# A change to a kernel

A Trainium2 kernel in raw Bass. Each change is traced through the code before it is run; then its result is given, and at the end why.

## The inputs

From the reference program:

~~~python
kernel_name = 'mk_gnn_ffn_d2_gnn_r32_20dd61'
~~~

The reference program's inputs, by name, type and shape:

~~~text
x: float32 [3125, 256]
src: int32 [53125]
dst: int32 [53125]
edge_attr_4: float32 [53125, 4]
edge_attr_8: float32 [53125, 8]
node_vec1: float32 [3125, 1]
L0_gnn_eps: float32 [1]
L0_gnn_W1: float32 [256, 512]
L0_gnn_b1: float32 [512]
L0_gnn_W2: float32 [512, 256]
L0_gnn_b2: float32 [256]
L0_gnn_gamma: float32 [256]
L0_gnn_beta: float32 [256]
L0_ffn_gate_w: float32 [256, 16]
L0_ffn_gate_b: float32 [16]
L0_ffn_w1: float32 [16, 256, 512]
L0_ffn_b1: float32 [16, 512]
L0_ffn_w2: float32 [16, 512, 256]
L0_ffn_b2: float32 [16, 256]
L0_ffn_gamma: float32 [256]
L0_ffn_beta: float32 [256]
L1_gnn_sc_w0: float32 [64, 64]
L1_gnn_sc_w1: float32 [64, 64]
L1_gnn_lin1_w0: float32 [64, 64]
L1_gnn_lin1_w1: float32 [64, 64]
L1_gnn_fc_w1: float32 [8, 64]
L1_gnn_fc_w2: float32 [64, 256]
L1_gnn_lin2_w00: float32 [64, 64]
L1_gnn_lin2_w01: float32 [64, 64]
L1_gnn_lin2_w10: float32 [64, 64]
L1_gnn_lin2_w11: float32 [64, 64]
L1_ffn_W1: float32 [256, 1024]
L1_ffn_b1: float32 [1024]
L1_ffn_Wg: float32 [1024, 8]
L1_ffn_bg: float32 [8]
L1_ffn_Wd: float32 [8, 1024, 256]
L1_ffn_bd: float32 [8, 256]
~~~

## The kernel

This version passes the check below. Parts that the changes do not touch are left out, as marked.

~~~python
from contextlib import ExitStack
import math
import concourse.bass as bass
from concourse import mybir
N, D = 3125, 256
E = 53125
P = 125
T = N // P
G = 5
NG = T // G
W = G * P
CUTS = [(0, 313), (313, W)]
# ... lines 13 to 19 left out
SLOTS = 8
NEB = -(-NEB // SLOTS) * SLOTS
TOK = 128
EPS = 1e-5
# ... lines 24 to 30 left out
F32, BF16, I32, U32 = mybir.dt.float32, mybir.dt.bfloat16, mybir.dt.int32, mybir.dt.uint32
ALU, ACT, AX = mybir.AluOpType, mybir.ActivationFunctionType, mybir.AxisListType
ds = bass.ds
# ... lines 34 to 37 left out
class Phase:
    spent = []
    def __init__(self, nc, name):
        self.nc, self.name, self.ctx, self.taken = nc, name, ExitStack(), []
# ... lines 42 to 51 left out
    def sb(self, name, shape, dt=F32):
        return self.ctx.enter_context(self.nc.sbuf_tensor(f"{self.name}_{name}", shape, dt))
    def ps(self, name, shape, dt=F32):
        return self.ctx.enter_context(self.nc.psum_tensor(f"{self.name}_ps_{name}", shape, dt))
    def sem(self, name):
        self.taken.append(self.nc.alloc_semaphore(f"{self.name}_{name}"))
        return self.taken[-1]
    def sems(self, name, n):
        return [self.sem(f"{name}{j}") for j in range(n)]
def load_inputs(nc, k):
    with Phase(nc, "load") as ph:
        rows = ph.sb("rows", [VEC_ROWS, 128])
        iota_i = ph.sb("iota_i", [128, N], I32)
        ps_cols = ph.ps("cols", [128, 128])
        loaded, zeroed, made = ph.sem("loaded"), ph.sem("zeroed"), ph.sem("made")
        cols_ready, copied = ph.sem("cols_ready"), ph.sem("copied")
# ... lines 68 to 70 left out
        def _(sp):
# ... lines 72 to 76 left out
            def vec(row, a):
                n = a.shape[-1] // 128 if len(a.shape) == 1 else a.shape[0] * a.shape[1] // 128
                src = a.rearrange("(r c) -> r c", c=128) if len(a.shape) == 1 else a.rearrange("e (r c) -> (e r) c", c=128)
                load(rows[row:row + n, :], src)
# ... lines 81 to 86 left out
            load(k.x_sb[0:P, :, :], k.x.rearrange("(t p) d -> p t d", p=P))
            load(k.gate_b[:, :], k.L0_ffn_gate_b.partition_broadcast(128))
            load(k.bg[:, :], k.L1_ffn_bg.partition_broadcast(128))
# ... lines 90 to 96 left out
        def _(pool):
            pool.memset(k.ident[:, :], 0.0).then_inc(zeroed, 1)
# ... lines 99 to 102 left out
            pool.iota(iota_i[:, :], pattern=[[1, N]], base=0, channel_multiplier=0).then_inc(made, 1)
            pool.wait_ge(zeroed, 3)
            pool.affine_select(out=k.ident[:, :], in_=k.ident[:, :], compare_op=ALU.not_equal, fill=1.0, base=0,
                               pattern=[[-1, 128]], channel_multiplier=1).then_inc(made, 1)
            pool.affine_select(out=k.below[:, :], in_=k.below[:, :], compare_op=ALU.is_gt, fill=0.0, base=-OFF,
                               pattern=[[1, VALS]], channel_multiplier=-1).then_inc(made, 1)
            pool.affine_select(out=k.tri[:, :], in_=k.tri[:, :], compare_op=ALU.is_gt, fill=0.0, base=0,
                               pattern=[[1, 128]], channel_multiplier=-1).then_inc(made, 1)
        @block.tensor
        def _(pe):
            pe.wait_ge(loaded, count)
            pe.wait_ge(made, 6)
# ... lines 115 to 120 stand in the diff
            dve.tensor_copy(k.iota[:, :], iota_i[:, :]).then_inc(copied, 1)
            dve.wait_ge(loaded, count)
# ... lines 123 to 128 stand in the diff
        self.std, self.rstd = ph.sb("ln_std", [128, G]), ph.sb("ln_rstd", [128, G])
        self.stats_done, self.mv_done = ph.sem("ln_stats_done"), ph.sem("ln_mv_done")
        self.std_done, self.rstd_done = ph.sem("ln_std_done"), ph.sem("ln_rstd_done")
        self.out_done, self.gate = ph.sem("ln_out_done"), ph.sem("ln_gate")
def ln_vector(dve, ln, i, source, target):
    for j in range(G):
        dve.bn_stats(ln.stats[0:P, j, :], source(j)).then_inc(ln.stats_done, 1)
    dve.wait_ge(ln.stats_done, i * G + G)
    pass_on(dve, ln.gate)
    for j in range(G):
        dve.bn_aggr(ln.mv[0:P, j, :], ln.stats[0:P, j, :]).then_inc(ln.mv_done, 1)
    dve.wait_ge(ln.std_done, i + 1)
    dve.wait_ge(ln.mv_done, i * G + G)
    dve.reciprocal(ln.rstd[0:P, :], ln.std[0:P, :]).then_inc(ln.rstd_done, 1)
    dve.wait_ge(ln.rstd_done, i + 1)
    for j in range(G):
        dve.tensor_scalar(target(j), source(j), ln.mv[0:P, j, 0:1], ln.rstd[0:P, j:j + 1],
                          ALU.subtract, ALU.mult).then_inc(ln.out_done, 1)
def ln_scalar(act, k, ln, i):
    act.wait_ge(ln.mv_done, i * G + G)
# ... lines 149 to 173 stand in the diff
            return held.enter_context(nc.sbuf_tensor(f"edges_{name}", shape, dt))
        e = Kept()
        e.rec = sb("rec", [128, EC, REC])
        e.onehot = sb("onehot", [128, ER, T, EG], BF16)
        e.cum = sb("cum", [128, ER + 1, T * EG], BF16)
        e.base = sb("base", [128, T * EG])
        e.unsorted = sb("unsorted", [128, 1], I32)
        count_edges(nc, k, e)
        place_edges(nc, k, e)
def count_edges(nc, k, e):
    BG = T * EG
    chunks = [(c, min(128, BG - c)) for c in range(0, BG, 128)]
    with Phase(nc, "count") as ph:
# ... lines 187 to 193 left out
        ps_tot = ph.ps("tot", [128, len(chunks)])
        ps_base = ph.ps("base", [128, BG])
        ps_falls = ph.ps("falls", [128, 1])
        dst_in, next_in, other_in = ph.sem("dst_in"), ph.sem("next_in"), ph.sem("other_in")
        step = ph.sem("step")
# ... lines 199 to 210 left out
        def _(act):
# ... lines 212 to 215 left out
            act.activation(e.rec[0:P, :, 0:8], ea8[0:P, :, :], ACT.Copy).then_inc(fields, 1)
            act.activation(e.rec[0:P, :, 8:12], ea4[0:P, :, :], ACT.Copy).then_inc(fields, 1)
# ... lines 218 to 235 left out
        def _(dve):
            done = [0]
            def chain(ins):
                done[0] += 1
                ins.then_inc(step, 1)
                dve.wait_ge(step, done[0])
# ... lines 242 to 271 left out
def place_edges(nc, k, e):
    BG = T * EG
    with Phase(nc, "place") as ph:
# ... lines 275 to 286 left out
        step, rank_step = ph.sem("step"), ph.sem("rank_step")
        rank_ready, rank_read, staged = ph.sem("rank_ready"), ph.sem("rank_read"), ph.sem("staged")
        scattered = ph.sems("scattered", G)
        tail_made, stored, tail_stored, gate = ph.sem("tail_made"), ph.sem("stored"), ph.sem("tail_stored"), ph.sem("gate")
# ... lines 291 to 328 left out
        def _(dve):
# ... lines 330 to 351 left out
            done = [0]
            def chain(ins):
                done[0] += 1
                ins.then_inc(step, 1)
                dve.wait_ge(step, done[0])
# ... lines 357 to 384 left out
def row(buf, at, lo=0, hi=None, parts=P):
    return buf[0:parts, ds(at, 1), lo:hi].rearrange("p o d -> p (o d)")
def node_ids(k, tile):
    return k.iota[:, ds(tile * P, P)].unsqueeze(1).to_broadcast([128, 2, P])
def sum_neighbours(nc, k):
    with Phase(nc, "sum") as ph:
        rec = [ph.sb(f"rec{s}", [128, 2, REC]) for s in range(SLOTS)]
        got = [[ph.sb(f"got{s}{u}", [128, D]) for u in range(2)] for s in range(SLOTS)]
        onehot = [ph.sb(f"onehot{s}", [128, 2, P]) for s in range(SLOTS)]
# ... lines 394 to 396 left out
        masked, gate = ph.sem("masked"), ph.sem("gate")
# ... lines 398 to 455 left out
def gin_mlp(nc, k):
    HID = 512
    HC = HID // 128
    with Phase(nc, "gin") as ph:
# ... lines 460 to 462 left out
        hid = ph.sb("hid", [128, HC, W])
        h2 = ph.sb("h2", [128, 2, NG, W])
        stats = ph.sb("stats", [128, 2, 2 * NG, 6])
        mv, std, rstd = ph.sb("mv", [128, 2, 2]), ph.sb("std", [128, 2]), ph.sb("rstd", [128, 2])
        scale, shift = ph.sb("scale", [128, 2]), ph.sb("shift", [128, 2])
        bn = ph.sb("bn", [128, 2, W])
        ps_t = [ph.ps(f"t{s}", [128, 2, 128]) for s in range(2)]
        ps_h = [ph.ps(f"h{s}", [128, 512]) for s in range(4)]
        w_in = ph.sem("w_in")
        h_made, turned, kept = ph.sem("h_made"), ph.sem("turned"), ph.sem("kept")
        hid_sum, hid_made, out_sum, out_made = ph.sem("hid_sum"), ph.sem("hid_made"), ph.sem("out_sum"), ph.sem("out_made")
        step, bn_std = ph.sem("step"), ph.sem("bn_std")
        bn_made, bn_turned, x_made, gate = ph.sem("bn_made"), ph.sem("bn_turned"), ph.sem("x_made"), ph.sem("gate")
# ... lines 476 to 481 left out
        def _(dve):
# ... lines 483 to 495 left out
            done = [4 * NG]
            def chain(ins):
                done[0] += 1
                ins.then_inc(step, 1)
                dve.wait_ge(step, done[0])
# ... lines 501 to 520 left out
        def _(act):
            with act.Fori(0, NG) as i:
# ... lines 523 to 527 left out
                for c, (a, b) in enumerate(CUTS):
                    for m in range(HC):
# ... lines 530 to 532 left out
                        act.activation(hid[:, m, a:b], ps_h[(c * HC + m) % 4][:, 0:b - a], ACT.Relu,
                                       bias=k.cols[:, GNN_B1 + m:GNN_B1 + m + 1]).then_inc(hid_made, 1)
# ... lines 535 to 582 left out
class Experts:
    def __init__(self, nc, ctx, name, n, picks, hid, own_w1):
        self.name, self.n, self.picks, self.hid, self.own_w1 = name, n, picks, hid, own_w1
        self.cols = T * picks
        self.blocks = (N * picks + n * (TOK - 1)) // TOK
        self.blocks += -self.blocks % 4
        def sb(what, shape, dt=F32):
            return ctx.enter_context(nc.sbuf_tensor(f"{name}_{what}", shape, dt))
        self.onehot = sb("onehot", [128, n, self.cols], BF16)
        self.prob = sb("prob", [128, self.cols])
        self.slot_i = sb("slot_i", [128, self.cols], I32)
        self.block_expert = sb("block_expert", [128, self.blocks], I32)
        self.rows = nc.dram_tensor(f"{name}_rows", [self.blocks * TOK, D], F32, kind="Internal").ap()
        self.results = nc.dram_tensor(f"{name}_results", [self.blocks * TOK, D], F32, kind="Internal").ap()
def pick_slots(nc, k, m):
# ... lines 598 to 601 left out
    with Phase(nc, f"{m.name}_slots") as ph:
# ... lines 603 to 615 left out
        step, zero_made, zero_stored = ph.sem("step"), ph.sem("zero_made"), ph.sem("zero_stored")
# ... lines 617 to 644 left out
        def _(dve):
            done = [0]
            def chain(ins):
                done[0] += 1
                ins.then_inc(step, 1)
                dve.wait_ge(step, done[0])
# ... lines 651 to 688 left out
        staged, gate = ph.sem("staged"), ph.sem("gate")
# ... lines 690 to 714 left out
def run_experts(nc, k, m, w1_dram, w2_dram, bias_row, function):
    HC = m.hid // 128
    S = 4
    with Phase(nc, f"{m.name}_run") as ph:
# ... lines 719 to 723 left out
        hid = [ph.sb(f"hid{b}", [128, HC, TOK]) for b in range(2)]
        res = [ph.sb(f"res{s}", [128, D]) for s in range(S)]
        HB = HC // 4
        ps_t = [ph.ps(f"t{b}", [128, 2, TOK]) for b in range(2)]
        ps_h = [[ph.ps(f"h{b}{c}", [128, 4, TOK]) for c in range(HB)] for b in range(2)]
        ps_r = [ph.ps(f"r{b}", [128, D]) for b in range(2)]
        w1_in, w2_in, rows_in, stored = (ph.sems(x, S) for x in ("w1_in", "w2_in", "rows_in", "stored"))
        turned, kept, hid_sum, hid_made, res_sum, res_made = (
            ph.sem(x) for x in ("turned", "kept", "hid_sum", "hid_made", "res_sum", "res_made"))
        gate = ph.sem("gate")
# ... lines 734 to 756 left out
        def _(pe):
# ... lines 758 to 761 left out
            def hidden(n, i, s, b, banks_used=True):
                pe.wait_ge(kept, n + 1)
                if m.own_w1:
                    landed(w1_in, i, s)
                if banks_used:
                    pe.wait_ge(hid_made, n - 1)
                for c in range(HC):
                    for q in range(2):
                        last = pe.matmul(ps_h[b][c // 4][:, c % 4, :], w1[s % n_w1][:, q, c * 128:(c + 1) * 128],
                                         rows_t[b][:, q, :], start=(q == 0), stop=(q == 1))
                    if c % 4 == 3:
                        last.then_inc(hid_sum, 1)
            def result(n, i, s, b, bank_used=True):
                landed(w2_in, i, s)
                pe.wait_ge(hid_made, n + 1)
# ... lines 777 to 781 left out
            def turn(i, first=False):
                for s in range(S):
# ... lines 784 to 787 left out
                    if not first or s >= 2:
                        pe.wait_ge(kept, n - 1)
                    for q in range(2):
                        last = pe.transpose(ps_t[b][:, q, :], rows[s][:, q * 128:(q + 1) * 128], k.ident[:, :])
                    last.then_inc(turned, 1)
                    if not first or s >= 2:
                        result(n - 2, i, s - 2, b, bank_used=not first)
# ... lines 795 to 797 left out
            hidden(m.blocks - 1, turns - 1, S - 1, 1)
# ... lines 799 to 801 left out
        def _(act):
            def turn(i, first=False):
                for s in range(S):
                    n, b = i * S + s, s % 2
                    e = act.value_load(m.block_expert[0:1, ds(n, 1)], min_val=0, max_val=m.n - 1) if m.own_w1 else 0
                    if not first or s >= 2:
                        act.wait_ge(res_sum, n - 1)
                    for c in range(HC):
                        if c % 4 == 0:
                            act.wait_ge(hid_sum, n * HB + c // 4 + 1)
                            pass_on(act, gate)
                        last = act.activation(hid[b][:, c, :], ps_h[b][c // 4][:, c % 4, :], function,
                                              bias=k.cols[:, ds(bias_row + c + e * HC, 1)] if m.own_w1 else
                                              k.cols[:, bias_row + c:bias_row + c + 1])
                    last.then_inc(hid_made, 1)
# ... lines 817 to 820 left out
        def _(dve):
            def finish(n, i, s, b, slot_used=True):
                dve.wait_ge(res_sum, n + 1)
                if slot_used:
                    dve.wait_ge(stored[s % S], i * 16 - (16 if s < 0 else 0))
                dve.tensor_copy(res[s % S][:, :], ps_r[b][:, :]).then_inc(res_made, 1)
            def turn(i, first=False, second=False):
                for s in range(S):
                    n, b = i * S + s, s % 2
                    dve.wait_ge(turned, n + 1)
                    dve.tensor_copy(rows_t[b][:, :, :], ps_t[b][:, :, :]).then_inc(kept, 1)
# ... lines 832 to 839 left out
        @block.gpsimd
        def _(pool):
            with pool.Fori(0, turns) as i:
                for s in range(S):
                    n = i * S + s
                    pool.wait_ge(res_made, n + 1)
                    pass_on(pool, gate)
# ... lines 847 to 926 stand in the diff
        ln = LayerNorm(ph)
        bias = ph.sb("bias", [m.n, D])
        idx_st = ph.sb("idx_st", [128, G, K], I32)
        got = ph.sb("got", [128, G, K, D])
        mix, mix_w = ph.sb("mix", [128, G, m.n, K]), ph.sb("mix_w", [128, G, m.n])
        mix_t = ph.sb("mix_t", [m.n, G, P])
        z, zn = ph.sb("z", [128, G, D]), ph.sb("zn", [128, G, D])
        ps_m = [ph.ps(f"m{s}", [128, 128]) for s in range(2)]
        ps_b = [ph.ps(f"b{s}", [128, D]) for s in range(2)]
# ... lines 936 to 939 left out
        bias_sum, z_made, zn_made, stored, gate = (ph.sem(x) for x in ("bias_sum", "z_made", "zn_made", "stored", "gate"))
# ... lines 941 to 943 left out
        def _(sp):
            sp.dma_start(bias[:, :], bias_dram).then_inc(bias_in, 16)
            if not norm:
                sp.wait_ge(zn_made, T)
                sp.dma_start(k.out.rearrange("(t p) d -> p t d", p=P), k.x_sb[0:P, :, :]).then_inc(stored, 16)
                sp.wait_ge(stored, 16)
        @block.gpsimd
        def _(pool):
            with pool.Fori(0, NG) as i:
                for j in range(G):
                    pool.wait_ge(idx_made, i * G + j + 1)
                    pass_on(pool, gate)
                    for q in range(K):
                        pool.indirect_dma_start(got[0:P, j, q, :], None, m.results,
                                                bass.IndirectOffsetOnAxis(ap=idx_st[0:P, j, q:q + 1].bitcast(U32), axis=0))\
                            .then_inc(got_in[j], 16)
        @block.vector
        def _(dve):
            with dve.Fori(0, NG) as i:
                for j in range(G):
                    dve.tensor_copy(idx_st[0:P, j, :], m.slot_i[0:P, ds((i * G + j) * K, K)]).then_inc(idx_made, 1)
                for j in range(G):
                    cols = ds((i * G + j) * K, K)
                    dve.tensor_tensor(mix[0:P, j, :, :], m.onehot[0:P, :, cols],
                                      m.prob[0:P, cols].unsqueeze(1).to_broadcast([P, m.n, K]), ALU.mult).then_inc(mix_made, 1)
                dve.wait_ge(mix_made, i * G + G)
                pass_on(dve, gate)
                for j in range(G):
                    dve.tensor_reduce(mix_w[0:P, j, :], mix[0:P, j, :, :], AX.X, ALU.add).then_inc(mixed, 1)
                for j in range(G):
                    base = row(k.xn_sb if norm else k.x_sb, i * G + j)
                    dve.wait_ge(bias_sum, i * G + j + 1)
                    pass_on(dve, gate)
                    dve.tensor_tensor(z[0:P, j, :], ps_b[j % 2][0:P, :], base, ALU.add).then_inc(z_made, 1)
                    dve.wait_ge(got_in[j], (i + 1) * 16 * K)
                    for q in range(K):
                        dve.wait_ge(z_made, (i * G + j) * ZS + q + 1)
                        ins = dve.scalar_tensor_tensor(z[0:P, j, :] if norm or q < K - 1 else base, got[0:P, j, q, :],
                                                       m.prob[0:P, ds((i * G + j) * K + q, 1)], z[0:P, j, :], ALU.mult, ALU.add)
                        ins.then_inc(z_made, 1)
                if norm:
# ... lines 985 to 987 left out
                    dve.wait_ge(ln.out_done, i * G + G)
# ... lines 989 to 994 left out
                    group = k.x_sb[0:P, ds(i * G, G), :]
                    dve.tensor_tensor(group, zn[0:P, :, :], group, ALU.add).then_inc(zn_made, 1)
            if not norm:
                dve.wait_ge(z_made, T * ZS)
                dve.sem_inc(zn_made, T)
# ... lines 1000 to 1009 left out
        def _(pe):
            pe.wait_ge(bias_in, 16)
            pe.sem_inc(mix_kept, 2)
            def tiles(i, first=False):
                for j in range(G):
                    pe.wait_ge(mixed, i * G + j + 1)
                    pe.wait_ge(mix_kept, i * G + j + 1)
                    pe.transpose(ps_m[j % 2][0:m.n, 0:P], mix_w[0:P, j, :], k.ident[0:P, 0:P]).then_inc(mix_turned, 1)
                for j in range(G):
                    pe.wait_ge(mix_kept, i * G + j + 3)
                    if not first or j >= 2:
                        pe.wait_ge(z_made, (i * G + j - 2) * ZS + 1)
                    pe.matmul(ps_b[j % 2][0:P, :], mix_t[:, j, :], bias[:, :], start=True, stop=True).then_inc(bias_sum, 1)
# ... lines 1023 to 1027 left out
def edge_table(nc, k):
    with Phase(nc, "table") as ph:
        ln = LayerNorm(ph)
        raw = ph.sb("raw", [128, 2, 2, 128])
        w = ph.sb("w", [128, 2, 2, 128])
        xs, xq, x_t = ph.sb("xs", [128, G, D]), ph.sb("xq", [128, G, D]), ph.sb("x_t", [128, G, 2, P])
        y = ph.sb("y", [128, G, D])
        ps_t = [ph.ps(f"t{s}", [128, 2, 128]) for s in range(2)]
# ... lines 1036 to 1038 left out
        apart, turned, kept, made, y_made, added = (ph.sem(x) for x in ("apart", "turned", "kept", "made", "y_made", "added"))
        stored, gate = ph.sem("stored"), ph.sem("gate")
# ... lines 1041 to 1073 left out
        def _(act):
            def tiles(i, first=False):
                ln_scalar(act, k, ln, i)
                for j in range(G):
                    act.wait_ge(ln.out_done, i * G + j + 1)
                    act.activation(xq[0:P, j, 0:MUL], xs[0:P, j, 0:MUL], ACT.Copy).then_inc(apart, 1)
                    act.activation(xq[0:P, j, MUL:D].rearrange("p (c u) -> p c u", c=3), vectors_apart(xs[0:P, j, :]), ACT.Copy)\
                       .then_inc(apart, 1)
                for j in range(G):
                    act.wait_ge(turned, i * G + j + 1)
                    act.activation(x_t[:, j, :, :], ps_t[j % 2][:, :, 0:P], ACT.Copy).then_inc(kept, 1)
                for j in range(G):
                    act.wait_ge(made, i * G + j + 1)
                    if not first:
                        act.wait_ge(stored, i * 16)
                    pass_on(act, gate)
                    act.activation(y[0:P, j, :], ps_y[j % 2][0:P, :], ACT.Copy, scale=k.node_a[0:P, ds(i * G + j, 1)])\
                       .then_inc(y_made, 1)
# ... lines 1092 to 1095 left out
        def _(pe):
            pe.wait_ge(w_made, 2)
            pe.sem_inc(kept, 2)
            def tiles(i, first=False):
                for j in range(G):
                    pe.wait_ge(apart, (i * G + j) * 2 + 2)
                    pe.wait_ge(kept, i * G + j + 1)
                    for q in range(2):
                        last = pe.transpose(ps_t[j % 2][:, q, 0:P], xq[0:P, j, q * 128:(q + 1) * 128], k.ident[0:P, 0:P])
                    last.then_inc(turned, 1)
                for j in range(G):
                    pe.wait_ge(kept, i * G + j + 3)
                    if not first or j >= 2:
                        pe.wait_ge(y_made, i * G + j - 1)
                        pe.wait_ge(added, (i * G + j - 1) * 2)
                    for which, ps in enumerate((ps_y, ps_s)):
                        for q in range(2):
                            last = pe.matmul(ps[j % 2][0:P, q * 128:(q + 1) * 128], x_t[:, j, q, :], w[:, which, q, :],
                                             start=True, stop=True)
                    last.then_inc(made, 1)
# ... lines 1116 to 1118 left out
def sum_messages(nc, k):
    with Phase(nc, "msg") as ph:
# ... lines 1121 to 1123 left out
        onehot = [ph.sb(f"onehot{b}", [128, 2, P]) for b in range(2)]
        onehot_ea0 = [ph.sb(f"onehot_ea0{b}", [128, 2, P]) for b in range(2)]
        attr_t = [ph.sb(f"attr_t{b}", [2 * REC, 128]) for b in range(2)]
        hid = [ph.sb(f"hid{b}", [128, 128]) for b in range(2)]
# ... lines 1128 to 1133 left out
        w_in, w_made = ph.sem("w_in"), ph.sem("w_made")
        rec_in, got_in = ph.sems("rec_in", SLOTS), ph.sems("got_in", SLOTS)
        attr_turned, attr_kept, hid_sum, hid_made, w_sum = (
# ... lines 1137 to 1139 left out
        fc1_zero, cleared, gate = ph.sem("fc1_zero"), ph.sem("cleared"), ph.sem("gate")
# ... lines 1141 to 1252 left out
        def _(dve):
# ... lines 1254 to 1267 left out
            def turn(i, first=False):
                tile_before = None if first else tile_of(i * SLOTS - 1)
                for s in range(SLOTS):
# ... lines 1271 to 1290 left out
                    dve.tensor_tensor(m[:, :, 4, :], w[:, :, 2, :], dot[b][:, :, :], ALU.mult).then_inc(msg_made, 1)
# ... lines 1292 to 1298 left out
def update_nodes(nc, k):
    FACTOR = C_X / math.sqrt(20.0) / math.sqrt(2 * MUL)
    with Phase(nc, "update") as ph:
# ... lines 1302 to 1304 left out
        ps_t = [ph.ps(f"t{s}", [128, 4, 128]) for s in range(2)]
        ps_o = [ph.ps(f"o{s}", [128, D]) for s in range(2)]
        raw_zero, raw_in, w_made, staged, turned, kept, made, added, gate = (
            ph.sem(x) for x in ("raw_zero", "raw_in", "w_made", "staged", "turned", "kept", "made", "added", "gate"))
# ... lines 1309 to 1317 left out
        def _(dve):
            dve.memset(raw[:, :, :], 0.0).then_inc(raw_zero, 1)
            dve.wait_ge(raw_in, 128)
            dve.tensor_scalar(w[:, :, :], raw[:, :, :], FACTOR, None, ALU.mult).then_inc(w_made, 1)
            dve.sem_inc(turned, G)
            with dve.Fori(0, NG) as i:
                for j in range(G):
                    dve.wait_ge(turned, i * G + j + 1)
                    pass_on(dve, gate)
                    dve.tensor_copy(tile[0:P, j, :, :].rearrange("p k v -> p (k v)"), row(k.agg, i * G + j)).then_inc(staged, 1)
                for j in range(G):
                    dve.wait_ge(made, i * G + j + 1)
                    pass_on(dve, gate)
                    x, a = row(k.x_sb, i * G + j), k.node_a[0:P, ds(i * G + j, 1)]
                    dve.scalar_tensor_tensor(x[:, 0:MUL], ps_o[j % 2][0:P, 0:MUL], a, x[:, 0:MUL], ALU.mult, ALU.add).then_inc(added, 1)
                    dve.scalar_tensor_tensor(vectors_apart(x), ps_o[j % 2][0:P, MUL:D].rearrange("p (c u) -> p c u", c=3), a,
                                             vectors_apart(x), ALU.mult, ALU.add).then_inc(added, 1)
        @block.scalar
        def _(act):
            with act.Fori(0, NG) as i:
                for j in range(G):
                    act.wait_ge(turned, i * G + j + 1 + G)
                    act.activation(tile_t[:, j, :, :], ps_t[j % 2][:, :, 0:P], ACT.Copy).then_inc(kept, 1)
        @block.tensor
        def _(pe):
            pe.wait_ge(w_made, 1)
            pe.sem_inc(kept, 2)
            def tiles(i, first=False):
                for j in range(G):
                    pe.wait_ge(staged, i * G + j + 1)
                    pe.wait_ge(kept, i * G + j + 1)
                    for q in range(4):
                        last = pe.transpose(ps_t[j % 2][:, q, 0:P], tile[0:P, j, q, :], k.ident[0:P, 0:P])
                    last.then_inc(turned, 1)
                for j in range(G):
                    pe.wait_ge(kept, i * G + j + 3)
                    if not first or j >= 2:
                        pe.wait_ge(added, (i * G + j - 1) * 2)
                    for h in range(2):
                        for q in (h, h + 2):
                            last = pe.matmul(ps_o[j % 2][0:P, h * 128:(h + 1) * 128], tile_t[:, j, q, :], w[:, q, :],
                                             start=(q == h), stop=(q == h + 2))
                    last.then_inc(made, 1)
            tiles(0, first=True)
            with pe.Fori(1, NG) as i:
                tiles(i)
# ... lines 1364 to 1383 stand in the diff
            sp.dma_start(w1[:, :, :], k.L1_ffn_W1.rearrange("(c p) h -> p c h", p=128)).then_inc(w_in, 16)
# ... lines 1385 to 1441 stand in the diff
                        pe.wait_ge(hid_made, i * H2 + c * HC + h + 1)
                        for q in range(2):
# ... lines 1444 to 1454 stand in the diff
          'L1_gnn_lin1_w0', 'L1_gnn_lin1_w1', 'L1_gnn_fc_w1', 'L1_gnn_fc_w2', 'L1_gnn_lin2_w00', 'L1_gnn_lin2_w01',
          'L1_gnn_lin2_w10', 'L1_gnn_lin2_w11', 'L1_ffn_W1', 'L1_ffn_b1', 'L1_ffn_Wg', 'L1_ffn_bg', 'L1_ffn_Wd',
          'L1_ffn_bd']
def build(nc, inputs, out, stop=99):
    k = Kept()
    (k.x, k.src, k.dst, k.edge_attr_4, k.edge_attr_8, k.node_vec1, k.L0_gnn_eps, k.L0_gnn_W1, k.L0_gnn_b1,
     k.L0_gnn_W2, k.L0_gnn_b2, k.L0_gnn_gamma, k.L0_gnn_beta, k.L0_ffn_gate_w, k.L0_ffn_gate_b, k.L0_ffn_w1,
# ... lines 1462 to 1466 left out
    with ExitStack() as ctx:
        def sb(name, shape, dt=F32):
            return ctx.enter_context(nc.sbuf_tensor(name, shape, dt))
        k.x_sb = sb("x_sb", [128, T, D])
        k.xn_sb = sb("xn_sb", [128, T, D])
        k.ident = sb("ident", [128, 128])
# ... lines 1473 to 1476 left out
        k.iota = sb("iota", [128, N])
        k.cols = sb("cols", [128, VEC_ROWS])
        k.gate_b = sb("gate_b", [128, 16])
        k.bg = sb("bg", [128, 8])
# ... lines 1481 to 1483 left out
        k.eps5 = sb("eps5", [128, 1])
        k.node_a = sb("node_a", [128, T])
# ... lines 1486 to 1489 left out
        k.xn_dram = dram("xn_dram", [N, D])
# ... lines 1491 to 1496 left out
        with nc.sbuf_tensor("agg0", [128, T, D], F32) as k.agg:
# ... lines 1498 to 1538 left out
~~~

## The check

Each version is built for the chip and then run in the instruction-level simulator with its race detector on. The run must end, and the outputs must be finite and agree with the reference within bounds. A version can fail by a data race, a semaphore race, a deadlock, NaN or inf, wrong values, a read of memory that it has not written, or a refusal by the build. The simulator fills memory that was never written with NaN and refuses most reads of bytes that still belong to an earlier tile.

## Change 1, to the kernel above

~~~diff
--- before.py
+++ after.py
@@ -115,6 +115,7 @@
             pe.transpose(ps_cols[:, 0:VEC_ROWS], rows[:, :], k.ident[0:VEC_ROWS, 0:VEC_ROWS]).then_inc(cols_ready, 1)
         @block.vector
         def _(dve):
+            dve.memset(k.eps5[:, :], EPS).then_inc(copied, 1)
             dve.wait_ge(cols_ready, 1)
             dve.tensor_copy(k.cols[:, :], ps_cols[:, 0:VEC_ROWS]).then_inc(copied, 1)
             dve.wait_ge(made, 6)
@@ -123,6 +124,31 @@
             dve.tensor_scalar(k.eps[:, :], k.eps[:, :], 1.0, None, ALU.add).then_inc(copied, 1)
 def pass_on(eng, gate):
     eng.sem_inc(gate, 1)
+class RowNorm:
+    def __init__(self, ph):
+        self.stats, self.mv = ph.sb("ln_stats", [128, T, 6]), ph.sb("ln_mv", [128, T, 2])
+        self.std, self.rstd = ph.sb("ln_std", [128, T]), ph.sb("ln_rstd", [128, T])
+        self.stats_done, self.mv_done = ph.sem("ln_stats_done"), ph.sem("ln_mv_done")
+        self.std_done, self.rstd_done = ph.sem("ln_std_done"), ph.sem("ln_rstd_done")
+        self.out_done = ph.sem("ln_out_done")
+def norm_stats(dve, k, ln):
+    with dve.Fori(0, NG) as i:
+        for j in range(G):
+            dve.bn_stats(row(ln.stats, i * G + j), row(k.x_sb, i * G + j)).then_inc(ln.stats_done, 1)
+    dve.wait_ge(ln.stats_done, T)
+    with dve.Fori(0, NG) as i:
+        for j in range(G):
+            dve.bn_aggr(row(ln.mv, i * G + j), row(ln.stats, i * G + j)).then_inc(ln.mv_done, 1)
+    dve.wait_ge(ln.std_done, 1)
+    dve.reciprocal(ln.rstd[0:P, :], ln.std[0:P, :]).then_inc(ln.rstd_done, 1)
+    dve.wait_ge(ln.mv_done, T)
+    dve.wait_ge(ln.rstd_done, 1)
+def norm_root(act, k, ln):
+    act.wait_ge(ln.mv_done, T)
+    act.activation(ln.std[0:P, :], ln.mv[0:P, :, 1], ACT.Sqrt, bias=k.eps5[0:P, 0:1]).then_inc(ln.std_done, 1)
+def norm_tile(dve, k, ln, tile, target):
+    dve.tensor_scalar(target, row(k.x_sb, tile), row(ln.mv, tile, 0, 1), ln.rstd[0:P, ds(tile, 1)],
+                      ALU.subtract, ALU.mult).then_inc(ln.out_done, 1)
 class LayerNorm:
     def __init__(self, ph):
         self.stats, self.mv = ph.sb("ln_stats", [128, G, 6]), ph.sb("ln_mv", [128, G, 2])
@@ -149,25 +175,26 @@
     act.activation(ln.std[0:P, :], ln.mv[0:P, :, 1], ACT.Sqrt, bias=k.eps5[0:P, 0:1]).then_inc(ln.std_done, 1)
 def first_norm(nc, k):
     with Phase(nc, "norm0") as ph:
-        ln = LayerNorm(ph)
-        stored, eps_made = ph.sem("stored"), ph.sem("eps_made")
+        ln = RowNorm(ph)
+        stored, gate = ph.sem("stored"), ph.sem("gate")
         block = ph.ctx.enter_context(nc.Block())
         @block.vector
         def _(dve):
-            dve.memset(k.eps5[:, :], EPS).then_inc(eps_made, 1)
+            norm_stats(dve, k, ln)
             with dve.Fori(0, NG) as i:
-                ln_vector(dve, ln, i, lambda j: k.x_sb[0:P, ds(i * G + j, 1), :].rearrange("p o d -> p (o d)"),
-                          lambda j: k.xn_sb[0:P, ds(i * G + j, 1), :].rearrange("p o d -> p (o d)"))
+                for j in range(G):
+                    norm_tile(dve, k, ln, i * G + j, row(k.xn_sb, i * G + j))
         @block.scalar
         def _(act):
-            act.wait_ge(eps_made, 1)
-            with act.Fori(0, NG) as i:
-                ln_scalar(act, k, ln, i)
+            norm_root(act, k, ln)
         @block.sync
         def _(sp):
-            sp.wait_ge(ln.out_done, T)
-            sp.dma_start(k.xn_dram.rearrange("(t p) d -> p t d", p=P), k.xn_sb[0:P, :, :]).then_inc(stored, 16)
-            sp.wait_ge(stored, 16)
+            with sp.Fori(0, NG) as i:
+                sp.wait_ge(ln.out_done, i * G + G)
+                pass_on(sp, gate)
+                sp.dma_start(k.xn_dram[ds(i * W, W), :].rearrange("(j p) d -> p j d", p=P), k.xn_sb[0:P, ds(i * G, G), :])\
+                  .then_inc(stored, 16)
+            sp.wait_ge(stored, 16 * NG)
 def sort_edges(nc, k):
     with ExitStack() as held:
         def sb(name, shape, dt=F32):
@@ -847,80 +874,114 @@
                     pool.dma_start(m.results[ds(n * TOK, TOK), :], res[s][:, :]).then_inc(stored[s], 16)
             for s in range(S):
                 pool.wait_ge(stored[s], 16 * turns)
+def best_of(dve, chain, logit, best, score, place, onehot, n, iota_down):
+    wide = [P, T, n]
+    chain(dve.tensor_reduce(best, logit, AX.X, ALU.max))
+    chain(dve.tensor_tensor(score, logit, best.unsqueeze(2).to_broadcast(wide), ALU.is_equal))
+    chain(dve.tensor_tensor(score, score, iota_down.unsqueeze(1).to_broadcast(wide), ALU.mult))
+    chain(dve.tensor_reduce(place, score, AX.X, ALU.max))
+    chain(dve.tensor_tensor(onehot, iota_down.unsqueeze(1).to_broadcast(wide), place.unsqueeze(2).to_broadcast(wide), ALU.is_equal))
+def make_iota_down(dve, chain, k, down, n):
+    chain(dve.tensor_scalar(down, k.iota[0:P, 0:n], -1.0, float(n), ALU.mult, ALU.add))
 def route_first(nc, k, m):
     with Phase(nc, "route0") as ph:
-        ln = LayerNorm(ph)
+        ln = RowNorm(ph)
         gw = ph.sb("gw", [128, 2, m.n])
-        xs, x_t = ph.sb("xs", [128, G, D]), ph.sb("x_t", [128, 2, W])
-        logit = ph.sb("logit", [128, G, m.n])
-        top, top_i, top_f = ph.sb("top", [128, G, 8]), ph.sb("top_i", [128, G, 8], U32), ph.sb("top_f", [128, G, 2])
-        diff, ratio, den = ph.sb("diff", [128, G]), ph.sb("ratio", [128, G]), ph.sb("den", [128, G])
-        ps_t = [ph.ps(f"t{s}", [128, 2, 128]) for s in range(2)]
-        ps_l = ph.ps("l", [128, G, m.n])
-        w_in, turned, kept, logit_sum = ph.sem("w_in"), ph.sem("turned"), ph.sem("kept"), ph.sem("logit_sum")
+        xs, x_t = ph.sb("xs", [128, G, D]), ph.sb("x_t", [128, G, 2, P])
+        logit, score = ph.sb("logit", [128, T, m.n]), ph.sb("score", [128, T, m.n])
+        first, rest, down = ph.sb("first", [128, T, m.n]), ph.sb("rest", [128, T, m.n]), ph.sb("down", [128, m.n])
+        best, place = ph.sb("best", [128, 2, T]), ph.sb("place", [128, T])
+        diff, ratio, den = ph.sb("diff", [128, T]), ph.sb("ratio", [128, T]), ph.sb("den", [128, T])
+        ps_t = [ph.ps(f"t{s}", [128, 2, 128]) for s in range(4)]
+        ps_l = [ph.ps(f"l{s}", [128, m.n]) for s in range(2)]
+        w_in, turned, kept, logit_sum, logit_made = (ph.sem(x) for x in ("w_in", "turned", "kept", "logit_sum", "logit_made"))
         spread, step, diff_made, ratio_made = ph.sem("spread"), ph.sem("step"), ph.sem("diff_made"), ph.sem("ratio_made")
         gate = ph.sem("gate")
         block = ph.ctx.enter_context(nc.Block())
-        STEPS = 2 + 2 * G + 5
         @block.sync
         def _(sp):
             sp.dma_start(gw[:, :, :], k.L0_ffn_gate_w.rearrange("(c p) e -> p c e", p=128)).then_inc(w_in, 16)
         @block.vector
         def _(dve):
-            with dve.Fori(0, NG) as i:
-                at = [i * STEPS]
-                def chain(ins):
-                    at[0] = at[0] + 1
-                    ins.then_inc(step, 1)
-                    dve.wait_ge(step, at[0])
-                    pass_on(dve, gate)
-                ln_vector(dve, ln, i, lambda j: row(k.x_sb, i * G + j), lambda j: xs[0:P, j, :])
-                dve.wait_ge(logit_sum, i * G + G)
-                chain(dve.tensor_tensor(logit[0:P, :, :], ps_l[0:P, :, :], k.gate_b[0:P, :].unsqueeze(1).to_broadcast([P, G, m.n]),
-                                        ALU.add))
-                for j in range(G):
-                    chain(dve.max(top[0:P, j, :], logit[0:P, j, :]))
-                    chain(dve.max_index(top_i[0:P, j, :], top[0:P, j, :], logit[0:P, j, :]))
-                chain(dve.tensor_copy(top_f[0:P, :, :], top_i[0:P, :, 0:2]))
-                dve.tensor_tensor(diff[0:P, :], top[0:P, :, 1], top[0:P, :, 0], ALU.subtract).then_inc(diff_made, 1)
-                dve.wait_ge(ratio_made, i + 1)
-                chain(dve.tensor_scalar(den[0:P, :], ratio[0:P, :], 1.0, None, ALU.add))
-                chain(dve.reciprocal(den[0:P, :], den[0:P, :]))
-                prob = m.prob[0:P, ds(i * 2 * G, 2 * G)].rearrange("p (j q) -> p j q", q=2)
-                chain(dve.tensor_copy(prob[:, :, 0], den[0:P, :]))
-                chain(dve.tensor_tensor(prob[:, :, 1], den[0:P, :], ratio[0:P, :], ALU.mult))
-                chain(dve.tensor_tensor(m.onehot[0:P, :, ds(i * 2 * G, 2 * G)],
-                                        top_f[0:P, :, :].rearrange("p j q -> p (j q)").unsqueeze(1).to_broadcast([P, m.n, 2 * G]),
-                                        k.iota[0:P, 0:m.n].unsqueeze(2).to_broadcast([P, m.n, 2 * G]), ALU.is_equal))
+            norm_stats(dve, k, ln)
+            def group(i, first_turn=False):
+                for j in range(G):
+                    if not first_turn:
+                        dve.wait_ge(turned, i * G + j - G + 1)
+                        dve.wait_ge(spread, i * G + j - G + 1)
+                    norm_tile(dve, k, ln, i * G + j, xs[0:P, j, :])
+                if not first_turn:
+                    logits(i - 1)
+            def logits(i):
+                for j in range(G):
+                    dve.wait_ge(logit_sum, i * G + j + 1)
+                    dve.tensor_tensor(row(logit, i * G + j), ps_l[j % 2][0:P, :], k.gate_b[0:P, :], ALU.add).then_inc(logit_made, 1)
+            group(0, first_turn=True)
+            with dve.Fori(1, NG) as i:
+                group(i)
+            logits(NG - 1)
+            done = [0]
+            def chain(ins):
+                done[0] += 1
+                ins.then_inc(step, 1)
+                dve.wait_ge(step, done[0])
+            dve.wait_ge(logit_made, T)
+            make_iota_down(dve, chain, k, down[0:P, :], m.n)
+            picks = m.onehot[0:P, :, :].rearrange("p e (t q) -> p q t e", q=2)
+            best_of(dve, chain, logit[0:P, :, :], best[0:P, 0, :], score[0:P, :, :], place[0:P, :], first[0:P, :, :], m.n, down[0:P, :])
+            chain(dve.tensor_copy(picks[:, 0, :, :], first[0:P, :, :]))
+            chain(dve.scalar_tensor_tensor(rest[0:P, :, :], first[0:P, :, :], -3.0e38, logit[0:P, :, :], ALU.mult, ALU.add))
+            best_of(dve, chain, rest[0:P, :, :], best[0:P, 1, :], score[0:P, :, :], place[0:P, :], picks[:, 1, :, :], m.n, down[0:P, :])
+            dve.tensor_tensor(diff[0:P, :], best[0:P, 1, :], best[0:P, 0, :], ALU.subtract).then_inc(diff_made, 1)
+            dve.wait_ge(ratio_made, 1)
+            chain(dve.tensor_scalar(den[0:P, :], ratio[0:P, :], 1.0, None, ALU.add))
+            chain(dve.reciprocal(den[0:P, :], den[0:P, :]))
+            prob = m.prob[0:P, :].rearrange("p (t q) -> p t q", q=2)
+            chain(dve.tensor_copy(prob[:, :, 0], den[0:P, :]))
+            chain(dve.tensor_tensor(prob[:, :, 1], den[0:P, :], ratio[0:P, :], ALU.mult))
         @block.scalar
         def _(act):
-            with act.Fori(0, NG) as i:
-                ln_scalar(act, k, ln, i)
+            norm_root(act, k, ln)
+            def tiles(i, first_turn=False):
                 for j in range(G):
                     act.wait_ge(ln.out_done, i * G + j + 1)
                     pass_on(act, gate)
                     act.activation(row(k.xn_sb, i * G + j), xs[0:P, j, :], ACT.Copy).then_inc(spread, 1)
                     act.wait_ge(turned, i * G + j + 1)
-                    pass_on(act, gate)
-                    act.activation(x_t[:, :, j * P:(j + 1) * P], ps_t[j % 2][:, :, 0:P], ACT.Copy).then_inc(kept, 1)
-                act.wait_ge(diff_made, i + 1)
-                act.activation(ratio[0:P, :], diff[0:P, :], ACT.Exp).then_inc(ratio_made, 1)
+                    if not first_turn:
+                        act.wait_ge(logit_sum, i * G + j - G + 1)
+                    act.activation(x_t[:, j, :, :], ps_t[j % 4][:, :, 0:P], ACT.Copy).then_inc(kept, 1)
+            tiles(0, first_turn=True)
+            with act.Fori(1, NG) as i:
+                tiles(i)
+            act.wait_ge(diff_made, 1)
+            act.activation(ratio[0:P, :], diff[0:P, :], ACT.Exp).then_inc(ratio_made, 1)
         @block.tensor
         def _(pe):
             pe.wait_ge(w_in, 16)
-            pe.sem_inc(kept, 2)
-            with pe.Fori(0, NG) as i:
+            def logits(i, first_turn=False):
+                for j in range(G):
+                    pe.wait_ge(kept, i * G + j + 1)
+                    if not first_turn or j >= 2:
+                        pe.wait_ge(logit_made, i * G + j - 1)
+                    for q in range(2):
+                        last = pe.matmul(ps_l[j % 2][0:P, :], x_t[:, j, q, :], gw[:, q, :], start=(q == 0), stop=(q == 1))
+                    last.then_inc(logit_sum, 1)
+            def transposes(i, first_turn=False):
                 for j in range(G):
                     pe.wait_ge(ln.out_done, i * G + j + 1)
-                    pe.wait_ge(kept, i * G + j + 1)
+                    if not first_turn:
+                        pe.wait_ge(kept, i * G)
+                    if j == 4:
+                        pe.wait_ge(kept, i * G + 1)
                     for q in range(2):
-                        last = pe.transpose(ps_t[j % 2][:, q, 0:P], xs[0:P, j, q * 128:(q + 1) * 128], k.ident[0:P, 0:P])
+                        last = pe.transpose(ps_t[j % 4][:, q, 0:P], xs[0:P, j, q * 128:(q + 1) * 128], k.ident[0:P, 0:P])
                     last.then_inc(turned, 1)
-                for j in range(G):
-                    pe.wait_ge(kept, i * G + j + 3)
-                    for q in range(2):
-                        last = pe.matmul(ps_l[0:P, j, :], x_t[:, q, j * P:(j + 1) * P], gw[:, q, :], start=(q == 0), stop=(q == 1))
-                    last.then_inc(logit_sum, 1)
+            transposes(0, first_turn=True)
+            logits(0, first_turn=True)
+            with pe.Fori(1, NG) as i:
+                transposes(i)
+                logits(i)
 def combine(nc, k, m, bias_dram, norm):
     K = m.picks
     with Phase(nc, f"{m.name}_combine") as ph:
@@ -1364,20 +1425,19 @@
 def route_second(nc, k, m):
     HC = m.hid // 128
     with Phase(nc, "route1") as ph:
-        ln = LayerNorm(ph)
+        ln = RowNorm(ph)
         w1, wg = ph.sb("w1", [128, 2, m.hid]), ph.sb("wg", [128, HC, m.n])
         xs, x_t, hid = ph.sb("xs", [128, G, D]), ph.sb("x_t", [128, 2, W]), ph.sb("hid", [128, HC, W])
-        logit, top, top_i = ph.sb("logit", [128, G, m.n]), ph.sb("top", [128, G, 8]), ph.sb("top_i", [128, G, 8], U32)
-        top_f, total = ph.sb("top_f", [128, G]), ph.sb("total", [128, G])
-        shifted, expd = ph.sb("shifted", [128, G, m.n]), ph.sb("expd", [128, G, m.n])
+        logit, score, picked = (ph.sb(x, [128, T, m.n]) for x in ("logit", "score", "picked"))
+        shifted, expd, down = ph.sb("shifted", [128, T, m.n]), ph.sb("expd", [128, T, m.n]), ph.sb("down", [128, m.n])
+        best, place, total = ph.sb("best", [128, T]), ph.sb("place", [128, T]), ph.sb("total", [128, T])
         ps_t = [ph.ps(f"t{s}", [128, 2, 128]) for s in range(2)]
         ps_h = [ph.ps(f"h{s}", [128, 512]) for s in range(4)]
         ps_l = ph.ps("l", [128, G, m.n])
-        w_in, turned, kept, hid_sum, hid_made, logit_sum = (
-            ph.sem(x) for x in ("w_in", "turned", "kept", "hid_sum", "hid_made", "logit_sum"))
+        w_in, turned, kept, hid_sum, hid_made, logit_sum, logit_made = (
+            ph.sem(x) for x in ("w_in", "turned", "kept", "hid_sum", "hid_made", "logit_sum", "logit_made"))
         spread, step, shift_made, exp_made, gate = (ph.sem(x) for x in ("spread", "step", "shift_made", "exp_made", "gate"))
         block = ph.ctx.enter_context(nc.Block())
-        STEPS = 1 + 2 * G + 4
         H2 = 2 * HC
         @block.sync
         def _(sp):
@@ -1385,57 +1445,77 @@
             sp.dma_start(wg[:, :, :], k.L1_ffn_Wg.rearrange("(c p) h -> p c h", p=128)).then_inc(w_in, 16)
         @block.vector
         def _(dve):
-            with dve.Fori(0, NG) as i:
-                at = [i * STEPS]
-                def chain(ins):
-                    at[0] = at[0] + 1
-                    ins.then_inc(step, 1)
-                    dve.wait_ge(step, at[0])
-                    pass_on(dve, gate)
-                ln_vector(dve, ln, i, lambda j: row(k.x_sb, i * G + j), lambda j: xs[0:P, j, :])
-                dve.wait_ge(logit_sum, i * G + G)
-                chain(dve.tensor_tensor(logit[0:P, :, :], ps_l[0:P, :, :], k.bg[0:P, :].unsqueeze(1).to_broadcast([P, G, m.n]), ALU.add))
-                for j in range(G):
-                    chain(dve.max(top[0:P, j, :], logit[0:P, j, :]))
-                    chain(dve.max_index(top_i[0:P, j, :], top[0:P, j, :], logit[0:P, j, :]))
-                chain(dve.tensor_copy(top_f[0:P, :], top_i[0:P, :, 0]))
-                dve.tensor_tensor(shifted[0:P, :, :], logit[0:P, :, :], top[0:P, :, 0:1].to_broadcast([P, G, m.n]), ALU.subtract)\
-                   .then_inc(shift_made, 1)
-                dve.wait_ge(exp_made, i + 1)
-                chain(dve.tensor_reduce(total[0:P, :], expd[0:P, :, :], AX.X, ALU.add))
-                chain(dve.reciprocal(m.prob[0:P, ds(i * G, G)], total[0:P, :]))
-                chain(dve.tensor_tensor(m.onehot[0:P, :, ds(i * G, G)], top_f[0:P, :].unsqueeze(1).to_broadcast([P, m.n, G]),
-                                        k.iota[0:P, 0:m.n].unsqueeze(2).to_broadcast([P, m.n, G]), ALU.is_equal))
+            norm_stats(dve, k, ln)
+            def logits(i):
+                dve.wait_ge(logit_sum, i + 1)
+                dve.tensor_tensor(logit[0:P, ds(i * G, G), :], ps_l[0:P, :, :], k.bg[0:P, :].unsqueeze(1).to_broadcast([P, G, m.n]),
+                                  ALU.add).then_inc(logit_made, 1)
+            def group(i, first_turn=False):
+                for j in range(G):
+                    if not first_turn:
+                        dve.wait_ge(turned, i * G + j - G + 1)
+                        dve.wait_ge(spread, i * G + j - G + 1)
+                    norm_tile(dve, k, ln, i * G + j, xs[0:P, j, :])
+                if not first_turn:
+                    logits(i - 1)
+            group(0, first_turn=True)
+            with dve.Fori(1, NG) as i:
+                group(i)
+            logits(NG - 1)
+            done = [0]
+            def chain(ins):
+                done[0] += 1
+                ins.then_inc(step, 1)
+                dve.wait_ge(step, done[0])
+            dve.wait_ge(logit_made, NG)
+            make_iota_down(dve, chain, k, down[0:P, :], m.n)
+            best_of(dve, chain, logit[0:P, :, :], best[0:P, :], score[0:P, :, :], place[0:P, :], picked[0:P, :, :], m.n, down[0:P, :])
+            dve.tensor_tensor(shifted[0:P, :, :], logit[0:P, :, :], best[0:P, :].unsqueeze(2).to_broadcast([P, T, m.n]), ALU.subtract)\
+               .then_inc(shift_made, 1)
+            chain(dve.tensor_copy(m.onehot[0:P, :, :].rearrange("p e t -> p t e"), picked[0:P, :, :]))
+            dve.wait_ge(exp_made, 1)
+            chain(dve.tensor_reduce(total[0:P, :], expd[0:P, :, :], AX.X, ALU.add))
+            chain(dve.reciprocal(m.prob[0:P, :], total[0:P, :]))
         @block.scalar
         def _(act):
-            with act.Fori(0, NG) as i:
-                ln_scalar(act, k, ln, i)
+            norm_root(act, k, ln)
+            def group(i, first_turn=False):
                 for j in range(G):
                     act.wait_ge(ln.out_done, i * G + j + 1)
                     pass_on(act, gate)
                     act.activation(row(k.xn_sb, i * G + j), xs[0:P, j, :], ACT.Copy).then_inc(spread, 1)
                     act.wait_ge(turned, i * G + j + 1)
-                    pass_on(act, gate)
                     act.activation(x_t[:, :, j * P:(j + 1) * P], ps_t[j % 2][:, :, 0:P], ACT.Copy).then_inc(kept, 1)
                 for c, (a, b) in enumerate(CUTS):
                     for h in range(HC):
                         act.wait_ge(hid_sum, i * H2 + c * HC + h + 1)
                         act.activation(hid[:, h, a:b], ps_h[h % 4][:, 0:b - a], ACT.Gelu,
                                        bias=k.cols[:, FFN1_B1 + h:FFN1_B1 + h + 1]).then_inc(hid_made, 1)
-                act.wait_ge(shift_made, i + 1)
-                act.activation(expd[0:P, :, :], shifted[0:P, :, :], ACT.Exp).then_inc(exp_made, 1)
+            with act.Fori(0, NG) as i:
+                group(i)
+            act.wait_ge(shift_made, 1)
+            act.activation(expd[0:P, :, :], shifted[0:P, :, :], ACT.Exp).then_inc(exp_made, 1)
         @block.tensor
         def _(pe):
             pe.wait_ge(w_in, 32)
             pe.sem_inc(kept, 2)
             pe.sem_inc(hid_made, 4)
-            with pe.Fori(0, NG) as i:
+            def logits(i, bank_used=True):
+                pe.wait_ge(hid_made, i * H2 + H2 + 4)
+                if bank_used:
+                    pe.wait_ge(logit_made, i)
+                for j in range(G):
+                    for h in range(HC):
+                        last = pe.matmul(ps_l[0:P, j, :], hid[:, h, j * P:(j + 1) * P], wg[:, h, :], start=(h == 0), stop=(h == HC - 1))
+                last.then_inc(logit_sum, 1)
+            def transposes(i):
                 for j in range(G):
                     pe.wait_ge(ln.out_done, i * G + j + 1)
                     pe.wait_ge(kept, i * G + j + 1)
                     for q in range(2):
                         last = pe.transpose(ps_t[j % 2][:, q, 0:P], xs[0:P, j, q * 128:(q + 1) * 128], k.ident[0:P, 0:P])
                     last.then_inc(turned, 1)
+            def hidden(i):
                 pe.wait_ge(kept, i * G + G + 2)
                 for c, (a, b) in enumerate(CUTS):
                     for h in range(HC):
@@ -1444,11 +1524,16 @@
                             last = pe.matmul(ps_h[h % 4][:, 0:b - a], w1[:, q, h * 128:(h + 1) * 128], x_t[:, q, a:b],
                                              start=(q == 0), stop=(q == 1))
                         last.then_inc(hid_sum, 1)
-                pe.wait_ge(hid_made, i * H2 + H2 + 4)
-                for j in range(G):
-                    for h in range(HC):
-                        last = pe.matmul(ps_l[0:P, j, :], hid[:, h, j * P:(j + 1) * P], wg[:, h, :], start=(h == 0), stop=(h == HC - 1))
-                    last.then_inc(logit_sum, 1)
+            transposes(0)
+            hidden(0)
+            transposes(1)
+            logits(0, bank_used=False)
+            hidden(1)
+            with pe.Fori(2, NG) as i:
+                transposes(i)
+                logits(i - 1)
+                hidden(i)
+            logits(NG - 1)
 _NAMES = ['x', 'src', 'dst', 'edge_attr_4', 'edge_attr_8', 'node_vec1', 'L0_gnn_eps', 'L0_gnn_W1', 'L0_gnn_b1',
           'L0_gnn_W2', 'L0_gnn_b2', 'L0_gnn_gamma', 'L0_gnn_beta', 'L0_ffn_gate_w', 'L0_ffn_gate_b', 'L0_ffn_w1',
           'L0_ffn_b1', 'L0_ffn_w2', 'L0_ffn_b2', 'L0_ffn_gamma', 'L0_ffn_beta', 'L1_gnn_sc_w0', 'L1_gnn_sc_w1',
~~~

### Trace

1. Hunks in order.
 - `load_inputs`: a `memset` of `k.eps5` on the Vector queue, counted on `copied`.
 - Helpers: `RowNorm`, `norm_stats`, `norm_root`, `norm_tile`, with statistics for all T = 25 tiles and one count each for `std_done` and `rstd_done`.
 - `first_norm`: uses the helpers; five group stores to `xn_dram` on `stored`.
 - `best_of` and `make_iota_down`: a new argmax.
 - `route_first`: `ps_t` goes to four buffers, `ps_l` from one [128, G, n] tensor to two [128, n] tensors, a new semaphore `logit_made`, `x_t` as [128, G, 2, P], and a skewed Vector loop (`group(i)`, then `logits(i - 1)`).
 - `route_second`: the same skew on Vector and TensorE, one `ps_l`, `logit_made` per group.

2. eps5. `dve.memset(k.eps5[:, :], EPS)` is in the load phase. Its first reader is `norm_root` in `norm0`, behind `mv_done >= T`. The Vector queue raises `mv_done` only after its stats, which follow the load phase. Printed Vector lines of `load_inputs` hold no wait on `copied`, so the extra count upsets none there. Later waits of the phase and its end are not printed.

3. Helpers. With NG = 5, `bn_stats` runs 25 times, then `dve.wait_ge(ln.stats_done, T)` stands before any `bn_aggr`. The Trainium skill says a same-engine read-after-write on Vector is not safe without a wait, so the question is whether each such read has one. `reciprocal` reads `std` behind `std_done >= 1`, raised by the Sqrt, which itself sits behind `mv_done >= 25`. The tiles read `mv` and `rstd` behind `mv_done >= T` and `rstd_done >= 1`. Every read has its wait.

4. `first_norm` store. For i = 0 SP waits `out_done >= 5`, for i = 4 it waits 25; the source is `xn_sb[0:P, ds(i*5, 5), :]`, the destination rows i·625 onward. Five DMAs share `stored`, where partial values would mislead, but the only wait is `16 * NG` = 80, the complete sum. Sound.

5. `best_of`. `down` holds n, n-1, ..., 1. `score` is the equality mask times `down`; its maximum picks the lowest index among ties; `onehot` compares `down` with that. Every instruction goes through `chain`, which waits on its own count. `rest` puts -3.0e38 on the first choice, finite in fp32. `picks[:, q, :, :]` views `m.onehot` as p, t, e with column t·2+q, matching `prob`. Values agree with the former top two.

6. `route_first`, `xs`. Vector at i = 1, j = 0 writes `xs[0]` behind `turned >= 1` and `spread >= 1`; at i = 4, j = 4 behind 20 and 20, the count of tile 19, its former occupant. Correct.

7. `route_first`, `ps_t[j % 4]`. At i = 0, j = 4 TensorE rewrites slot 0 behind `kept >= 1`, which is tile 0's copy out. At i = 1 it waits `kept >= 5`, so all earlier copies are done, and at j = 4 `kept >= 6`. The old `pe.sem_inc(kept, 2)` is gone, and the waits carry no offset of 2, so they agree. `x_t[:, j]` is rewritten behind `logit_sum >= i*G + j - G + 1`, that tile's last matmul. Correct.

8. `route_first`, `ps_l[j % 2]`. TensorE writes behind
 `if not first_turn or j >= 2: pe.wait_ge(logit_made, i * G + j - 1)`
 and Vector reads in `logits(i)`, raising `logit_made` per tile. With n = i·G + j the wait allows tiles 0..n-2 to be read. That is the right distance if the slot last held tile n-2.
 - i = 0: tiles 0, 2, 4 use slot 0, tiles 1, 3 slot 1. j = 2 waits 1, j = 3 waits 2, j = 4 waits 3. Good.
 - i = 1, j = 0: n = 5, slot `0 % 2` = 0. The last tile in slot 0 is tile 4, since G = 5 is odd and the slot restarts with j. The wait is `logit_made >= 4`, which is tiles 0..3. Tile 4's read would need 5.
 - i = 1, j = 1: slot 1, last tile 3, wait 5. Good.
 - i = 4, j = 0: n = 20, slot 0 last held tile 19, wait 19, needed 20. Same hole.

9. Is tile 4's read ordered before tile 5's matmul by something else? Vector runs `group(0)`, then at i = 1 norm tiles 5..9, and only then `logits(0)`, whose last instruction reads `ps_l[0]` for tile 4. TensorE reaches `logits(1)` after `transposes(1)`, which waits `out_done` up to 10 and `kept >= 5` and 6. The `out_done` counts are raised by norm tiles 5..9, issued before `logits(0)`, so they say nothing about it. ScalarE's `kept` 6 depends on `out_done` 6, `turned` 6 and `logit_sum >= 1`; none descends from the read of tile 4. `logit_made >= 4` descends from tile 3's read only. No edge remains. The matmul has `start=(q == 0)` and writes the same bytes that `dve.tensor_tensor(row(logit, ...), ps_l[j % 2][0:P, :], ...)` reads. The Trainium skill also says a TensorE write and a Vector read in one bank and quadrant at once is a collision error. The lag was harmless when Vector drained a group before normalising the next; the skew removes that.

10. Deadlock in `route_first`? Vector's tiles 5..9 need `turned` and `spread` 1..5, given by TensorE's `transposes(0)` and ScalarE's `tiles(0)`. TensorE stops in `logits(0)` at j = 2 for `logit_made >= 1`; Vector reaches `logits(0)` without needing it, and then gives 1. No cycle.

11. `route_second`. `ps_t[j % 2]` also restarts at slot 0, and `kept >= i*G + j + 1` with offset 2 leaves tile n-1 open at j = 0. There `hidden(i - 1)` waits `kept >= (i-1)*G + G + 2` earlier on the TensorE queue, so all five copies are done. `ps_l` has one buffer: `logits(i)` waits `logit_made >= i`, which is group i-1 read. `hid` is rewritten by Gelu of group i only behind `hid_sum` of `hidden(i)`, which TensorE issues after `logits(i - 1)`, and matmuls complete in program order. At the tail, `shifted`, `expd` and `total` stand behind `shift_made` and `exp_made`. Nothing is open.

12. Weighing. Only the slot reuse at the group boundary of `route_first` is open: at i = 1..4 the matmul into `ps_l[0]` for tile 5i has no order with Vector's read of tile 5i-1. On an ordinary schedule the read probably finishes during the five transposes, so values could come out right, but the missing edge is present on every schedule and the race detector should meet it. No build refusal or earlier failure shows. The forecast is a data race on `ps_l[0]` in `route0`.

Verdict before the run: it fails with a data race (chance of passing: 6 in 100).

### Result

The version failed with a data race.

~~~text
PsumBankConflict: PSUM bank conflict (core 0): PE WRITE(route0_ps_l0) and the earlier DVE READ(route0_ps_l0) both use PSUM bank 4, partitions 0-31, and nothing orders them: the earlier instruction is DVE instruction #797 and engine PE is only synchronized with DVE instructions through #796.
Prior Instruction I-2889 : DVE TensorTensor out=[dt.float32@route0_logit_set:R[DVE_tmp_2894][[400, 125], [1, 16]]] in=[dt.float32@route0_ps_l0_set:[[16, 125], [1, 16]], dt.float32@gate_b_set:[[16, 125], [1, 16]]] op=AluOpType.add  update:S[route0_logit_made]++1
Current Instruction I-3142 :  PE Matmult wait:S[route0_logit_made]>=R[PE_tmp_3139] out=[dt.float32@route0_ps_l0_set:[[16, 125], [1, 16]]] in=[dt.float32@route0_gw_set:[[32, 128], [1, 16]], dt.float32@route0_x_t_set:[[1250, 128], [1, 125]]] start_tensor_calc=True stop_tensor_calc=False tile_size=(128, 128) tile_position=(0, 0) 
~~~

## Trying a fix

Step 8 found it: TensorE's write I-3142 to `route0_ps_l0` is likely tile 5; DVE #797 is tile 4's read, and `logit_made >= 4` reaches only #796. Slot reuse at j = 0 needs `logit_made >= i * G`. Non-skewed phases with this lag are likely covered by earlier waits.

~~~diff
--- before.py
+++ after.py
@@ -964,5 +964,5 @@
                     pe.wait_ge(kept, i * G + j + 1)
                     if not first_turn or j >= 2:
-                        pe.wait_ge(logit_made, i * G + j - 1)
+                        pe.wait_ge(logit_made, i * G + max(j - 1, 0))
                     for q in range(2):
                         last = pe.matmul(ps_l[j % 2][0:P, :], x_t[:, j, q, :], gw[:, q, :], start=(q == 0), stop=(q == 1))
~~~

At j = 0 TensorE now waits for all i * G tiles before it rewrites slot 0; j = 1 to 4 keep their counts. Vector gives count i * G in `logits(i - 1)`, which needs only earlier `logit_sum` counts and group i - 1's `turned` and `spread`, so no cycle forms. No semaphore or space is added. The remaining risk is a second fault in the untried parts, such as `route_second` or the four-dimensional `picks` views. Chance of passing: 88 in 100.

The patched version passed the check.

The pass bears out the cause: one changed count closes the gap, with the skewed loop and both `ps_l` buffers kept. It cures the fault. For j = 0 the new count is exactly the former occupant's read; for j = 1 to 4 the counts are unchanged. The missing order between tile 5i's matmul and the read of tile 5i-1, which it supplies, was the fault itself. The patched version was not run on a chip.

## Why change 1 failed

The deciding rule, from the code: the write must be ordered after the last read of the same buffer, by its own wait or by an earlier one, and at a group boundary here that read is one tile back. Before the change `ps_l` was one `[128, G, m.n]` tensor, and Vector read it before it normalised the next group, whose `out_done` counts TensorE waited for.

A chip can be harmed: nothing stops the matmul overwriting unread logits, and the Trainium skill's PSUM page says that a TensorE write meeting a VectorE read in one bank and quadrant raises an error, and that the colliding read mostly gets wrong data. Whether they meet is a matter of timing and was not run.

The trace in hindsight. The forecast was right. Steps 8 and 9 decided it: a count one short, and no other edge to supply the order. The message agrees with both; the trip i = 1 is likely, since the message prints no trip.

Step 9 has one false remark: "The lag was harmless when Vector drained a group before normalising the next". The earlier `route_first` had no `logit_made` and no such lag, since each tile of a group had its own column block.

Step 2 can be made more exact. Vector's part of `load_inputs` is printed to its last line, the `tensor_scalar` on `k.eps`, and holds no wait on `copied`. What stays left out are lines of the SP and Pool parts and the rest of `Phase`, with whatever it does at its end. The patched version keeps the `xs` and `route_second` schemes that steps 6 and 11 closed.

To carry over. When a double-buffer index is taken from an inner loop counter that restarts each group, check the wait at the group boundary: with an odd group size the previous user of the slot is one tile back, not two. Check it again when the reader's loop is skewed, since counts that once came after the read may now be raised before it.
